# Layer norm, per-channel cross-batch attention and NF4 gated feed-forward layer

A Trainium2 kernel in raw Bass, and a series of changes to it. Each change is traced through the code, then its result is given.

The kernel normalises four batches of `x`, keeps them transposed in SBUF as fp16 high and low parts, and turns NF4 weight codes into weights one unit at a time. Phase 1 walks `NT` column tiles of eight chunks `q`: the sync engine loads codes and stores results to `inter_scr`, the scalar engine forms table lines and Silu, the vector engine takes maxima, dequantises and multiplies, Pool splits values into high and low parts, and the tensor engine transposes and multiplies. At chunks 6 and 7 of the loop tiles, Pool builds `xf`, from which the scalar and vector engines form batch-pair products in `part` for a softmax over the batches. Phase 2 reads the stored values back, applies the down weights, mixes the batches and adds `x`. Order between engines comes from hand-written semaphores with cumulative counts, such as 32 on `code_in` per weight unit and one on `inter_made` per chunk.

## The inputs

The reference program's inputs, by name, type and shape:

~~~text
L0_attn_x: float32 [4, 1024, 1024]
L0_ffn_gate_codes: int32 [2752, 1024]
L0_ffn_gate_scales: float32 [2752, 16]
L0_ffn_up_codes: int32 [2752, 1024]
L0_ffn_up_scales: float32 [2752, 16]
L0_ffn_down_codes: int32 [1024, 2752]
L0_ffn_down_scales: float32 [1024, 43]
~~~

## The kernel

This version passes the check below. Parts that the changes do not touch are left out, as marked.

~~~python
from contextlib import ExitStack
import numpy as np
import concourse.bass as bass
from concourse import mybir
ALU = mybir.AluOpType
ACT = mybir.ActivationFunctionType
AX = mybir.AxisListType
F32 = mybir.dt.float32
F16 = mybir.dt.float16
BF16 = mybir.dt.bfloat16
I32 = mybir.dt.int32
RMAX = bass.bass_isa.ReduceOp.max
P = 128
EPS = 1e-5
NF4 = [-1.0, -0.6961928009986877, -0.5250730514526367, -0.39491748809814453, -0.28444138169288635,
       -0.18477343022823334, -0.09105003625154495, 0.0, 0.07958029955625534, 0.16093020141124725,
       0.24611230194568634, 0.33791524171829224, 0.44070982933044434, 0.5626170039176941, 0.7229568362236023, 1.0]
def nf4_lines():
    f = np.float32
    def near(v, n):
        v = f(v)
        out, up, down = [v], v, v
        for _ in range(n):
            up, down = np.nextafter(up, f(9)), np.nextafter(down, f(-9))
            out += [up, down]
        return out
    def line(k, sign):
        v0, v1 = f(sign * NF4[k]), f(sign * NF4[k + 1])
        slope = float(v1) - float(v0)
        offset = float(v0) - slope * (k - 7)
        for a in near(slope, 8):
            for b in near(offset, 24):
                if (f(np.float64(a) * (k - 7) + np.float64(b)) == v0
                        and f(np.float64(a) * (k - 6) + np.float64(b)) == v1):
                    return float(a), float(b)
        raise AssertionError(k)
    return [line(k, 1.0) for k in (8, 10, 12, 14)], [(float(f(NF4[6])), 0.0)] + [line(k, -1.0) for k in (4, 2, 0)]
def build(nc, x, gate_codes, gate_scales, up_codes, up_scales, down_codes, down_scales, out):
    NB, C, H = x.shape
    I = gate_codes.shape[0]
    QB = 64
    NQ = C // P
    CH = NB * P
    KT = H // P
    FT = I // P
    REST = I - FT * P
    NT = FT + 1
    HALF = H // 2
    GB = H // QB
    DB = I // QB
    NU = 3 * FT + 2
    assert REST == QB and NB == 4 and KT == 8 and NQ == 8 and FT % 2 == 1
    XS, WS = 10, 8
    IS = 7
    pos_lines, neg_lines = nf4_lines()
    inter_scr = nc.dram_tensor("inter_scr", [NQ, NB, P, 2, NT * P], F16, kind="Internal").ap()
    wd_scr = nc.dram_tensor("wd_scr", [2, P, NT, 2, HALF], F16, kind="Internal").ap()
    prob_scr_t = nc.dram_tensor("prob_scr", [17, H], F32, kind="Internal")
    prob_scr = prob_scr_t.ap()
    with ExitStack() as ctx:
        def sb(name, shape, dt):
            return ctx.enter_context(nc.sbuf_tensor(name, shape, dt))
        def sem(name):
            return ctx.enter_context(nc.semaphore(name))
        big = sb("big", [P, NQ * 2 * KT * CH], F16)
        XT = big[:, :].rearrange("p (q s k t) -> p q s k t", q=NQ, s=2, k=KT)
        ARENA_KB = 68
        arena = sb("arena", [P, ARENA_KB * 256], F32)
        def carve(kb, size_kb, dt=F32):
            v = arena[:, int(kb * 256):int((kb + size_kb) * 256)]
            return v if dt == F32 else v.bitcast(dt)
# ... lines 72 to 131 left out
        ps = ctx.enter_context(nc.psum_tensor("ps", [P, 8, 512], F32))
# ... lines 133 to 191 left out
        def unit(i, a):
            return 2 + 3 * i + a
        def kind_of(i, a):
            if isinstance(i, int) and i == FT - 1:
                return [("last", FT), ("down", FT - 1), ("down_last", FT)][a]
            return [("gate", i + 1), ("up", i + 1), ("down", i)][a]
        def attend_chunk(att, par, q):
            return None if att is None or q < 6 else 2 * par + q - 6
        def phase1(eng, tile, done_first=None):
            tile(0, 0, None)
            tile(1, 1, None)
            with eng.Fori(1, KT + 1) as pr:
                tile(pr * 2, 0, pr - 1)
                tile(pr * 2 + 1, 1, pr - 1)
            for i in range(2 * KT + 2, FT + 1):
                tile(i, i % 2, None)
        def is_first(i):
            return isinstance(i, int) and i < 2
        block = ctx.enter_context(nc.Block())
        @block.sync
        def _(sp):
# ... lines 213 to 216 left out
            sp.dma_start(s_d[:, :, :], down_scales.rearrange("(t p) b -> p t b", p=P)).then_inc(scales_in, 16)
            def load_codes(w, kind, t):
                if not (isinstance(w, int) and w == 0):
                    sp.wait_ge(u_made, w)
                if kind in ("gate", "up"):
                    src = gate_codes if kind == "gate" else up_codes
                    for a in (0, 64):
                        sp.dma_start(codes[a:a + 64, :], src[bass.ds(t * P + a, 64), :]).then_inc(code_in, 16)
                elif kind == "last":
                    sp.dma_start(codes[0:REST, :], gate_codes[FT * P:I, :]).then_inc(code_in, 16)
                    sp.dma_start(codes[REST:P, :], up_codes[FT * P:I, :]).then_inc(code_in, 16)
                else:
                    n = P if kind == "down" else REST
                    dst = codes[:, 0:KT * n].rearrange("p (t c) -> p t c", c=n)
                    src = down_codes.rearrange("(t p) i -> p t i", p=P)
                    for a in (4, 0):
                        sp.dma_start(dst[:, a:a + 4, :], src[:, a:a + 4, bass.ds(t * P, n)]).then_inc(code_in, 16)
            def load_x(q, n):
                if not (isinstance(q, int) and q == 0):
                    sp.wait_ge(xt_done, q * 4 + (n - 3))
                sp.dma_start(x_ring[n], x[n, bass.ds(q * P, P), :]).then_inc(x_in[n], 16)
            load_codes(0, "gate", 0)
            for n in range(NB):
                load_x(0, n)
            load_codes(1, "up", 0)
            load_codes(2, "gate", 1)
            with sp.Fori(1, NQ) as q:
                for n in range(NB):
                    load_x(q, n)
            def store_wd(i, t, kind):
                w = unit(i, 2) if kind == "down" and not (isinstance(i, int) and i == FT - 1) else unit(i, t - FT + 2)
                rows = P if kind == "down" else REST
                sp.wait_ge(tp_evac, w * 2 + 2)
                for hh in (0, 1):
                    sp.dma_start(wd_scr[hh, 0:rows, bass.ds(t, 1), :, :].rearrange("p o s h -> p (o s) h"),
                                 wd_stage[0:rows, :, hh * HALF:(hh + 1) * HALF]).then_inc(wd_out, 16)
            def tile(i, par, att):
                last = isinstance(i, int) and i == FT
                for q in range(NQ):
                    if not last and q == 1:
                        load_codes(unit(i, 1), *kind_of(i, 1))
                    if not last and q == 3:
                        load_codes(unit(i, 2), *kind_of(i, 2))
                    if not (isinstance(i, int) and i >= FT - 1) and q == 5:
                        nxt = i + 1
                        load_codes(unit(nxt, 0), *kind_of(nxt, 0))
                    if isinstance(i, int) and i == FT - 1 and q == 5:
                        store_wd(i, FT - 1, "down")
                    if not last and q == 7:
                        k, t = kind_of(i, 2)
                        store_wd(i, t, k)
                    sp.wait_ge(ihl_made, (i * NQ + q) * 2 + 2)
                    rows = slice(REST, P) if last else slice(0, P)
                    n_rows = REST if last else P
                    for s in (1, 0):
                        sp.dma_start(
                            inter_scr[q, :, 0:n_rows, s, bass.ds(i * P, P)].rearrange("n p t -> p n t"),
                            inter_hl[q % 2][rows, s, :].rearrange("p (n t) -> p n t", n=NB),
                        ).then_inc(inter_out[q % 2], 16)
                    if isinstance(i, int) and i == FT - 2 and q == 7:
                        sp.wait_ge(pt_evac, 1)
                        sp.dma_start(prob_scr[:, :], prob_t).then_inc(prob_out, 16)
                    if last:
                        load_wd(q)
            per = XT.shape[2] * XT.shape[3] * CH // (2 * HALF)
            pieces = {0: [(0, 0, 8)], 1: [(0, 8, 16)], 2: [(0, 16, NT)], 3: [(1, 0, 10)], 5: [(1, 10, NT)]}
            def load_wd(q):
# ... lines 284 to 297 left out
            def load_inter(e, q, n):
                s = (e * NQ + q) * NB + n
                if not (isinstance(q, int) and s < 2):
                    sp.wait_ge(y_done, s - 1)
                dst = it_sb[n % 2]
                src = inter_scr[bass.ds(q, 1), n, :, :, :].rearrange("o p s c -> (o p) s c")
                sp.dma_start(dst[:, :, 0:FT, :].rearrange("p s k t -> p s (k t)"), src[:, :, 0:FT * P]).then_inc(it_in[n % 2], 16)
                sp.dma_start(dst[0:REST, :, FT, :], src[0:REST, :, FT * P:NT * P]).then_inc(it_in[n % 2], 16)
            def load_x2(e, q, b):
                if not (isinstance(q, int) and e == 0 and q < 2):
                    sp.wait_ge(o_made, (e * NQ + q - 1) * NB)
                sp.dma_start(x2[b], x[:, bass.ds(q * P, P), e * HALF:(e + 1) * HALF].rearrange("n p h -> p n h")).then_inc(x2_in[b], 16)
            def load_prob(e):
                src = bass.AP(prob_scr_t, e * HALF, [[0, P], [H, 16], [1, HALF]])
                sp.dma_start(prob_b, src).then_inc(pb_in, 16)
            def store_out(e, q, n):
                s = (e * NQ + q) * NB + n
                sp.wait_ge(o_made, s + 1)
                sp.dma_start(out[n, bass.ds(q * P, P), e * HALF:(e + 1) * HALF], o_sb[n % 2]).then_inc(o_out[n % 2], 16)
# ... lines 317 to 321 left out
            def half(e, q, b, final=False):
                for n in range(NB):
                    if n == 0 and not final:
                        load_x2(e, q + 1, 1 - b)
                    if n < 2:
                        load_inter(e, q, n + 2)
                    elif not final:
                        load_inter(e, q + 1, n - 2)
                    store_out(e, q, n)
# ... lines 331 to 338 left out
                half(e, 1, 1)
                with sp.Fori(1, NQ // 2 - 1) as pr:
                    half(e, pr * 2, 0)
                    half(e, pr * 2 + 1, 1)
                half(e, NQ - 2, 0)
                half(e, NQ - 1, 1, final=True)
            for b in (0, 1):
                sp.wait_ge(o_out[b], 16 * NQ * NB)
        @block.gpsimd
        def _(pool):
            g = nc.gpsimd
            g.memset(id32[:], 0.0).then_inc(idents, 1)
            g.memset(zero[:, :], 0.0).then_inc(idents, 1)
            pool.wait_ge(idents, 2)
            g.affine_select(out=id32[:], in_=id32[:], compare_op=ALU.not_equal, fill=1.0, base=0,
                            pattern=[[-1, P]], channel_multiplier=1).then_inc(idents, 1)
            pool.wait_ge(idents, 3)
            g.tensor_copy(id16[:], id32[:]).then_inc(idents, 1)
            def hilo(w, n=1024):
                pool.wait_ge(w_made, w + 1)
                if not (isinstance(w, int) and w == 0):
                    pool.wait_ge(tp_done, w)
                g.tensor_tensor(w_hl[:, 0, 0:n], w_f[:, 0:n], zero[:, 0:1].to_broadcast([P, n]), ALU.add).then_inc(hilo_made, 1)
                pool.wait_ge(hilo_made, w * 2 + 1)
                g.tensor_tensor(w_hl[:, 1, 0:n], w_f[:, 0:n], w_hl[:, 0, 0:n], ALU.subtract).then_inc(hilo_made, 1)
            pool.wait_ge(prep, 10)
            g.partition_all_reduce(f_all[:, :], f_part[:, :], P, RMAX).then_inc(f_red, 1)
            hilo(0)
            hilo(1)
            def size(i, a):
                return KT * REST if kind_of(i, a)[0] == "down_last" else 1024
            def tile(i, par, att):
                last = isinstance(i, int) and i == FT
                rows = slice(REST, P) if last else slice(0, P)
                for q in range(NQ):
                    if not last and q in (1, 3, 5):
                        a = q // 2
                        hilo(unit(i, a), size(i, a))
                    j = attend_chunk(att, par, q)
                    if j is not None:
                        c = att * 4 + j
                        if j == 0:
                            pool.wait_ge(pair_made, att + 1)
                        else:
                            pool.wait_ge(ttr_done, c * 6)
                            pool.wait_ge(sq_done, c * 4)
                        v = [XT[:, 2 * j:2 * j + 2, s, bass.ds(att, 1), :].rearrange("p q o t -> p q (o t)") for s in (0, 1)]
                        g.tensor_tensor(xf.rearrange("p (q t) -> p q t", q=2), v[0], v[1], ALU.add).then_inc(xf_made, 1)
                    k = i * NQ + q
                    if last and q == 0:
                        pool.wait_ge(ihl_made, k * 2)
                    pool.wait_ge(inter_made, k + 1)
                    if not (isinstance(k, int) and k < 2):
                        pool.wait_ge(inter_out[q % 2], (i * 4 + q // 2) * 32)
                    hi, lo = inter_hl[q % 2][rows, 0, :], inter_hl[q % 2][rows, 1, :]
                    src = inter_f[q % 2][rows, :]
                    g.tensor_tensor(hi, src, zero[rows, 0:1].to_broadcast([rows.stop - rows.start, CH]), ALU.add).then_inc(ihl_made, 1)
                    pool.wait_ge(ihl_made, k * 2 + 1)
                    g.tensor_tensor(lo, src, hi, ALU.subtract).then_inc(ihl_made, 1)
            phase1(pool, tile)
            pool.wait_ge(ihl_made, NT * NQ * 2)
            def half(e, q, b):
                for n in range(NB):
                    s = (e * NQ + q) * NB + n
                    pool.wait_ge(sg_made, s + 1)
                    if not (isinstance(s, int) and s < 2):
                        pool.wait_ge(o_out[n % 2], (e * NQ + q) * 32 + (n // 2) * 16)
                    g.tensor_tensor(o_sb[n % 2], sg[n % 2], x2[b][:, n, :], ALU.add).then_inc(o_made, 1)
            for e in (0, 1):
                half(e, 0, 0)
                half(e, 1, 1)
                with pool.Fori(1, NQ // 2) as pr:
                    half(e, pr * 2, 0)
                    half(e, pr * 2 + 1, 1)
        @block.scalar
        def _(act):
            a_ = nc.scalar
            def line_set(w, second, n=1024):
                first = isinstance(w, int) and w == 0
                for j, (slope, offset) in enumerate(neg_lines if second else pos_lines):
                    c = (3 if second else 0) + j - 1
                    if j == 0:
                        if not second:
                            act.wait_ge(u_made, w + 1)
                            if not first:
                                act.wait_ge(w_made, w)
                        dst = acc_n if second else acc_p
                    else:
                        if c >= 2:
                            act.wait_ge(max_done, w * 6 + c - 1)
                        dst = ring[c % 2]
                    if second and j == 0:
                        a_.activation(dst[:, 0:n], u_sb[:, 0:n], ACT.Relu, scale=slope).then_inc(lines, 1)
                    else:
                        a_.activation(dst[:, 0:n], u_sb[:, 0:n], ACT.Copy, bias=offset, scale=slope).then_inc(lines, 1)
            for w in (0, 1):
                line_set(w, False)
                line_set(w, True)
            act.wait_ge(consts, 1)
            def x_batch(q, h, first=False, final=False):
                b = q * 2 + h
                if not final:
                    act.wait_ge(mv_done, b * 2 + 2)
                    if not first:
                        act.wait_ge(newton, b * 5)
                    vin = mvt[:, :, 1]
                    a_.activation(y[:, 0:2], vin, ACT.Sqrt, bias=eps_t[:, 0:1], scale=2.0 ** (-2 * XS)).then_inc(root, 1)
                if not first:
                    pq, ph = (q, 0) if h else (q - 1, 1)
                    for j in (0, 1):
                        n = 2 * ph + j
                        if not (isinstance(pq, int) and pq * 4 + n == 0):
                            act.wait_ge(fenced, pq * 4 + n)
                        act.wait_ge(xt_done, pq * 4 + n + 1)
                        a_.activation(fence[:, 0:1], eps_t[:, 0:1], ACT.Copy).then_inc(fenced, 1)
                        dst = XT[:, bass.ds(pq, 1), 0, :, n * P:(n + 1) * P].rearrange("p o k t -> p (o k) t")
                        a_.activation(dst, xp[n % 2], ACT.Copy).then_inc(x_hi, 1)
            x_batch(0, 0, first=True)
            x_batch(0, 1)
            with act.Fori(1, NQ) as q:
                x_batch(q, 0)
                x_batch(q, 1)
            x_batch(NQ, 0, final=True)
            def tile(i, par, att):
                last = isinstance(i, int) and i == FT
                for q in range(NQ):
                    if not last and q < 6:
                        a = q // 2
                        n = KT * REST if kind_of(i, a)[0] == "down_last" else 1024
                        line_set(unit(i, a), q % 2 == 1, n)
                    j = attend_chunk(att, par, q)
                    if j is not None:
                        act.wait_ge(xf_made, att * 4 + j + 1)
                        if j == 0:
                            act.wait_ge(pair_made, att + 1)
                        v = xf.rearrange("p (q n t) -> p q n t", q=2, n=NB)
                        for n in range(NB):
                            at = [0, 4, 7, 9][n]
                            if n:
                                act.wait_ge(sq_done, (att * 4 + j) * 4 + n)
                            a_.activation(junk_a[:, :].rearrange("p (q t) -> p q t", q=2), v[:, :, n, :], ACT.Square,
                                                accum_out=part[:, at, j:j + 1]).then_inc(sq_done, 1)
                    if isinstance(i, int) and i == FT - 3 and q == 6:
                        act.wait_ge(soft2, 2 * NB)
                        a_.activation(sc[:, :, 0:16], sc[:, :, 0:16], ACT.Exp, scale=2.0 ** (-2 * XS) / float(H) ** 0.5).then_inc(expd, 1)
                    k = i * NQ + q
                    act.wait_ge(g_done, k + 1)
                    if not (isinstance(k, int) and k < 2):
                        act.wait_ge(inter_made, k - 1)
                    src = ps[0:REST, q % 2, :] if last else ps[:, q % 2, :]
                    dst = sil[q % 2][REST:P, :] if last else sil[q % 2]
                    scale = gb_cur[0:REST, par:par + 1] if last else gb_cur[:, par:par + 1]
                    if q == 0:
                        act.wait_ge(gb_made, i + 1)
                    a_.activation(dst, src, ACT.Silu, scale=scale).then_inc(silu_done, 1)
            phase1(act, tile)
            def half(e, q, b):
                for n in range(NB):
                    s = (e * NQ + q) * NB + n
                    act.wait_ge(ffn_made, s + 1)
                    if not (isinstance(s, int) and s < 1):
                        act.wait_ge(sg_made, s)
                    a_.activation(gate2, ffn, ACT.Silu).then_inc(g2_made, 1)
            for e in (0, 1):
                half(e, 0, 0)
                half(e, 1, 1)
                with act.Fori(1, NQ // 2) as pr:
                    half(e, pr * 2, 0)
                    half(e, pr * 2 + 1, 1)
        @block.vector
        def _(dve):
            v_ = nc.vector
            v_.memset(part[:, :, :], 0.0).then_inc(pair_made, 1)
            v_.memset(eps_t[:, :], EPS * 2.0 ** (-2 * XS)).then_inc(consts, 1)
            steps = [0]
            def step(ins, wait=True):
                ins.then_inc(prep, 1)
                steps[0] += 1
                if wait:
                    dve.wait_ge(prep, steps[0])
            dve.wait_ge(scales_in, 16 * 5)
            step(v_.tensor_reduce(mx[:, 0:NT], s_g[:, :, :], AX.X, ALU.max, apply_absolute_value=True), False)
            step(v_.tensor_reduce(mx[:, NT:NT + FT], s_u[:, :, :], AX.X, ALU.max, apply_absolute_value=True), False)
            step(v_.tensor_reduce(mx[:, 2 * NT:], s_d[:, :, :], AX.X, ALU.max, apply_absolute_value=True))
            step(v_.tensor_copy(mx[:, 2 * NT - 1:2 * NT], mx[:, NT - 1:NT]))
# ... lines 524 to 526 left out
            step(v_.reciprocal(inv[:, :], mx[:, :]))
            step(v_.tensor_scalar(inv[:, :], inv[:, :], 2.0 ** WS, None, ALU.mult))
            step(v_.tensor_tensor(gu_prod[:, :], mx[:, 0:NT], mx[:, NT:2 * NT], ALU.mult))
            step(v_.tensor_reduce(f_part[:, :], gu_prod[:, :], AX.X, ALU.max))
            step(v_.tensor_tensor(s_g[:, :, :], s_g[:, :, :], inv[:, 0:NT].unsqueeze(2).to_broadcast([P, NT, GB]), ALU.mult), False)
            step(v_.tensor_tensor(s_u[:, :, :], s_u[:, :, :], inv[:, NT:NT + FT].unsqueeze(2).to_broadcast([P, FT, GB]), ALU.mult), False)
            step(v_.tensor_tensor(s_d[:, :, :], s_d[:, :, :], inv[:, 2 * NT:].unsqueeze(2).to_broadcast([P, KT, DB]), ALU.mult), False)
            step(v_.tensor_scalar(gate_back[:, :], mx[:, 0:NT], 2.0 ** (-XS - WS), None, ALU.mult))
            dve.wait_ge(f_red, 1)
            step(v_.reciprocal(f_inv[:, :], f_all[:, :]))
            step(v_.tensor_scalar(up_back[:, :], mx[:, NT:2 * NT], f_inv[:, 0:1], 2.0 ** (-XS - WS - IS), ALU.mult, ALU.mult), False)
            step(v_.tensor_scalar(sc[:, :, 16:17].rearrange("p t o -> p (t o)"), mx[:, 2 * NT:], f_all[:, 0:1], 2.0 ** (IS - WS), ALU.mult, ALU.mult))
            def shift(w, n=1024):
                dve.wait_ge(code_in, w * 32 + 32)
                if not (isinstance(w, int) and w == 0):
                    dve.wait_ge(lines, w * 8)
                v_.tensor_scalar(u_sb[:, 0:n], codes[:, 0:n], -7.0, None, ALU.add).then_inc(u_made, 1)
            def maxima(w, second, n=1024):
                acc = acc_n if second else acc_p
                for j in (1, 2, 3):
                    c = (3 if second else 0) + j - 1
                    dve.wait_ge(lines, w * 8 + (4 if second else 0) + j + 1)
                    if j > 1:
                        dve.wait_ge(max_done, w * 6 + c)
                    v_.tensor_tensor(acc[:, 0:n], acc[:, 0:n], ring[c % 2][:, 0:n], ALU.max).then_inc(max_done, 1)
            def dequant(w, kind, t, n=1024):
# ... lines 553 to 555 left out
                if not (isinstance(w, int) and w == 0):
                    dve.wait_ge(hilo_made, w * 2)
                if kind in ("gate", "up", "last"):
                    tab = s_u if kind == "up" else s_g
                    s = tab[:, bass.ds(t, 1), :].rearrange("p o b -> p (o b)")
                    shape, split = [P, GB, QB], "p (b c) -> p b c"
                    v_.tensor_tensor(w_f[:, :].rearrange(split, c=QB), acc_p[:, :].rearrange(split, c=QB),
                                     s.unsqueeze(2).to_broadcast(shape), ALU.mult).then_inc(w_made, 1)
                else:
                    nb = n // KT // QB
# ... lines 566 to 584 left out
            for w, kind in ((0, "gate"), (1, "up")):
# ... lines 586 to 589 left out
                evacuate(w, kind, 0)
            v_.tensor_scalar(gb_cur[:, 0:1], gate_back[:, 0:1], 1.0, None, ALU.mult).then_inc(gb_made, 1)
            def x_lo_part(q, h):
                for j in (0, 1):
                    n = 2 * h + j
                    dve.wait_ge(x_hi, q * 4 + n + 1)
                    hi, lo = [XT[:, bass.ds(q, 1), s, :, n * P:(n + 1) * P].rearrange("p o k t -> p (o k) t") for s in (0, 1)]
                    v_.tensor_tensor(lo, xp[n % 2], hi, ALU.subtract).then_inc(x_lo, 1)
            def x_batch(q, h, first=False):
                b = q * 2 + h
                for j in (0, 1):
                    n = 2 * h + j
                    dve.wait_ge(x_in[n], q * 16 + 16)
                    for m in (0, 1):
                        v_.bn_stats(st[:, j, 6 * m:6 * m + 6], x_ring[n][:, m * 512:(m + 1) * 512]).then_inc(bn_done, 1)
                dve.wait_ge(bn_done, b * 4 + 4)
                v_.tensor_scalar(fence[:, 1:2], eps_t[:, 0:1], 1.0, None, ALU.mult)
                for j in (0, 1):
                    v_.bn_aggr(mvt[:, j, :], st[:, j, :]).then_inc(mv_done, 1)
                if not first:
                    x_lo_part(*((q, 0) if h else (q - 1, 1)))
                vin = mvt[:, :, 1]
                dve.wait_ge(mv_done, b * 2 + 2)
                v_.tensor_scalar(y[:, 2:4], vin, EPS, 2.0 ** (-2 * XS), ALU.add, ALU.mult).then_inc(newton, 1)
                dve.wait_ge(root, b + 1)
                v_.reciprocal(y[:, 4:6], y[:, 0:2]).then_inc(newton, 1)
                dve.wait_ge(newton, b * 5 + 2)
                v_.tensor_tensor(y[:, 4:6], y[:, 4:6], y[:, 2:4], ALU.mult).then_inc(newton, 1)
                dve.wait_ge(newton, b * 5 + 3)
                v_.tensor_tensor(y[:, 6:8], y[:, 4:6], y[:, 0:2], ALU.add).then_inc(newton, 1)
                dve.wait_ge(newton, b * 5 + 4)
                v_.tensor_scalar(y[:, 6:8], y[:, 6:8], 0.5, None, ALU.mult).then_inc(newton, 1)
                dve.wait_ge(newton, b * 5 + 5)
                v_.reciprocal(y[:, 8:10], y[:, 6:8]).then_inc(rstd_made, 1)
                dve.wait_ge(rstd_made, b + 1)
                v_.tensor_scalar(rstd[:, bass.ds(b * 2, 2)], y[:, 8:10], 1.0, None, ALU.mult)
                v_.tensor_scalar(mean[:, bass.ds(b * 2, 2)], mvt[:, :, 0], 1.0, None, ALU.mult)
                for j in (0, 1):
                    n = 2 * h + j
                    v_.tensor_scalar(x_ring[n], x_ring[n], mvt[:, j, 0:1], y[:, 8 + j:9 + j], ALU.subtract, ALU.mult).then_inc(xn_ready, 1)
            x_batch(0, 0, first=True)
            x_batch(0, 1)
            with dve.Fori(1, NQ) as q:
                x_batch(q, 0)
                x_batch(q, 1)
            x_lo_part(NQ - 1, 1)
            PAIRS = [(n, m) for n in range(NB) for m in range(n, NB)]
            def softmax():
                c = [0]
                def st_(ins):
                    c[0] += 1
                    ins.then_inc(soft, 1)
                    dve.wait_ge(soft, c[0])
                dve.wait_ge(pair_made, KT + 1)
                at = 0
                for n in range(NB):
                    k = NB - n
                    st_(v_.tensor_copy(sc[:, :, 4 * n + n:4 * n + 4], pair[:, :, at:at + k]))
                    if k > 1:
                        st_(v_.tensor_copy(sc[:, :, 4 * (n + 1) + n:4 * (NB - 1) + n + 1:4], pair[:, :, at + 1:at + k]))
                    at += k
                s3 = [sc[:, :, 4 * n:4 * n + 4] for n in range(NB)]
                for n in range(NB):
                    v_.tensor_reduce(mxs[:, :, n:n + 1], s3[n], AX.X, ALU.max).then_inc(soft2, 1)
                dve.wait_ge(soft2, NB)
                for n in range(NB):
                    v_.tensor_tensor(s3[n], s3[n], mxs[:, :, n:n + 1].to_broadcast([P, KT, NB]), ALU.subtract).then_inc(soft2, 1)
                dve.wait_ge(soft2, 2 * NB)
            def softmax_end():
                dve.wait_ge(expd, 1)
                s3 = [sc[:, :, 4 * n:4 * n + 4] for n in range(NB)]
                for n in range(NB):
                    v_.tensor_reduce(mxs[:, :, n:n + 1], s3[n], AX.X, ALU.add).then_inc(soft2, 1)
                dve.wait_ge(soft2, 3 * NB)
                v_.reciprocal(mxs[:, :, :], mxs[:, :, :]).then_inc(soft2, 1)
                dve.wait_ge(soft2, 3 * NB + 1)
                for n in range(NB):
                    v_.tensor_tensor(s3[n], s3[n], mxs[:, :, n:n + 1].to_broadcast([P, KT, NB]), ALU.mult).then_inc(soft2, 1)
                dve.wait_ge(soft2, 4 * NB + 1)
                diag = sc[:, :, 0:16:5]
                v_.tensor_scalar(diag, diag, 1.0, None, ALU.add).then_inc(soft2, 1)
                dve.wait_ge(soft2, 4 * NB + 2)
                v_.tensor_scalar(sc[:, :, 0:16], sc[:, :, 0:16], 2.0 ** -XS, None, ALU.mult).then_inc(soft2, 1)
            def tile(i, par, att):
                last = isinstance(i, int) and i == FT
                rows = slice(REST, P) if last else slice(0, P)
                for q in range(NQ):
                    if not last and q < 6:
                        a = q // 2
                        kind, t = kind_of(i, a)
                        n = KT * REST if kind == "down_last" else 1024
                        maxima(unit(i, a), q % 2 == 1, n)
                        if q % 2:
                            if a < 2:
                                shift(unit(i, a + 1), KT * REST if kind_of(i, a + 1)[0] == "down_last" else 1024)
                            elif not (isinstance(i, int) and i == FT - 1):
                                shift(unit(i, 3))
                            dequant(unit(i, a), kind, t, n)
                    j = attend_chunk(att, par, q)
                    if j is not None:
                        dve.wait_ge(xf_made, att * 4 + j + 1)
                        xv = xf.rearrange("p (q n t) -> p q n t", q=2, n=NB)
                        done = 0
                        for at, (n, m) in enumerate(PAIRS):
                            if n != m:
                                if done:
                                    dve.wait_ge(ttr_done, (att * 4 + j) * 6 + done)
                                done += 1
                                v_.tensor_tensor_reduce(
                                    junk_v[:, :].rearrange("p (q t) -> p q t", q=2), xv[:, :, n, :], xv[:, :, m, :], 1.0, 0.0,
                                    ALU.mult, ALU.add, part[:, at, j:j + 1]).then_inc(ttr_done, 1)
                        if j == 3:
                            dve.wait_ge(ttr_done, att * 24 + 24)
                            dve.wait_ge(sq_done, att * 16 + 16)
                            v_.tensor_reduce(pair[:, bass.ds(att, 1), :].rearrange("p o c -> p (o c)"), part[:, :, :], AX.X, ALU.add).then_inc(pair_made, 1)
                    if isinstance(i, int) and i == FT - 3:
                        if q == 6:
                            softmax()
                        if q == 7:
                            softmax_end()
                    if isinstance(i, int) and i == FT - 2 and q == 6:
                        dve.wait_ge(pt_done, 1)
                        v_.tensor_copy(prob_t, ps[0:17, 6:8, :].rearrange("p b c -> p (b c)")).then_inc(pt_evac, 1)
                    if not last and q == 7:
                        v_.tensor_scalar(gb_cur[:, 1 - par:2 - par], gate_back[:, bass.ds(i + 1, 1)], 1.0, None, ALU.mult).then_inc(gb_made, 1)
                    if not last and q in (3, 5, 7):
                        a = q // 2 - 1
                        kind, t = kind_of(i, a)
                        d = None if kind not in ("down", "down_last") else t
                        evacuate(unit(i, a), kind, 1 - par, d)
                    k = i * NQ + q
                    dve.wait_ge(silu_done, k + 1)
                    if last:
                        dve.wait_ge(g_done, k + 1)
                    else:
                        dve.wait_ge(up_done, k + 1)
                    if not (isinstance(k, int) and k < 2):
                        dve.wait_ge(ihl_made, (k - 1) * 2)
                    src = ps[rows, q % 2, :] if last else ps[:, 2 + q % 2, :]
                    v_.scalar_tensor_tensor(inter_f[q % 2][rows, :], src, up_back[rows, bass.ds(i, 1)],
                                            sil[q % 2][rows, :], ALU.mult, ALU.mult).then_inc(inter_made, 1)
            phase1(dve, tile)
            dve.wait_ge(e_in, 16)
            def half(e, q, b):
                qq = e * NQ + q
                dve.wait_ge(x2_in[b], (qq // 2 if isinstance(qq, int) else pr_uses(e, q)) * 16 + 16)
                if not (isinstance(qq, int) and qq == 0):
                    dve.wait_ge(msg_step, qq * NB * 7)
                for m in range(NB):
                    v_.tensor_scalar(xn2[:, m, :], x2[b][:, m, :], mean[:, bass.ds(q * 4 + m, 1)],
                                     rstd[:, bass.ds(q * 4 + m, 1)], ALU.subtract, ALU.mult).then_inc(xn2_made, 1)
                for n in range(NB):
                    s = qq * NB + n
                    base = s * 7
                    if not (isinstance(s, int) and s == 0):
                        dve.wait_ge(sg_made, s)
                    for m in range(NB):
                        dve.wait_ge(xn2_made, qq * NB + m + 1)
                        if m >= 2:
                            dve.wait_ge(msg_step, base + 2 * m - 1)
                        v_.tensor_tensor(msg if m == 0 else prod, prob_b[:, 4 * n + m, :], xn2[:, m, :], ALU.mult).then_inc(msg_step, 1)
                        if m > 0:
                            dve.wait_ge(msg_step, base + 2 * m)
                            v_.tensor_tensor(msg, msg, prod, ALU.add).then_inc(msg_step, 1)
                    dve.wait_ge(y_done, s + 1)
                    if not (isinstance(s, int) and s == 0):
                        dve.wait_ge(g2_made, s)
                    v_.tensor_tensor(ffn, ps[:, n, :], e_b[:, e * HALF:(e + 1) * HALF], ALU.mult).then_inc(ffn_made, 1)
                    dve.wait_ge(g2_made, s + 1)
                    dve.wait_ge(msg_step, base + 7)
                    if not (isinstance(s, int) and s < 2):
                        dve.wait_ge(o_made, s - 1)
                    v_.tensor_tensor(sg[n % 2], msg, gate2, ALU.mult).then_inc(sg_made, 1)
            def pr_uses(e, q):
                raise AssertionError
# ... lines 765 to 773 left out
        def _(pe):
            t_ = nc.tensor
            pe.wait_ge(idents, 4)
            def transpose_unit(w, kind):
                pe.wait_ge(hilo_made, w * 2 + 2)
                if not (isinstance(w, int) and w == 0):
                    pe.wait_ge(tp_evac, w * 2)
                n = REST if kind == "down_last" else P
                for s in (0, 1):
                    for k in range(KT):
                        ins = t_.transpose(tp[s][0:n, k * P:(k + 1) * P], w_hl[:, s, k * n:(k + 1) * n], id16[:, :])
                ins.then_inc(tp_done, 1)
            transpose_unit(0, "gate")
            transpose_unit(1, "up")
            def transpose_x(q, n):
                pe.wait_ge(xn_ready, q * 4 + n + 1)
                if not (isinstance(q, int) and q * 4 + n < 2):
                    pe.wait_ge(x_lo, q * 4 + n - 1)
                for k in range(KT):
                    ins = t_.transpose(xp[n % 2][:, k, :], x_ring[n][:, k * P:(k + 1) * P], id32[:, :])
                ins.then_inc(xt_done, 1)
            for n in range(NB):
                transpose_x(0, n)
# ... lines 797 to 799 left out
            TERMS = [(0, 0), (0, 1), (1, 0)]
            def tile(i, par, att):
                last = isinstance(i, int) and i == FT
                for q in range(NQ):
                    k_ = i * NQ + q
                    if q == 0:
                        if isinstance(i, int) and i == 0:
                            pe.wait_ge(tp_evac, 4)
                            pe.wait_ge(x_hi, NQ * NB)
                            pe.wait_ge(x_lo, NQ * NB)
                        else:
                            pe.wait_ge(tp_evac, 2 * unit(FT - 1, 0) + 2 if last else i * 6 + 2)
                    if not (isinstance(k_, int) and k_ < 2):
                        pe.wait_ge(silu_done, k_ - 1)
                        if last:
                            pe.wait_ge(inter_made, k_ - 1)
                    for k in range(KT):
                        for a, b in TERMS:
                            ins = t_.matmul(ps[:, q % 2, :], w_t[:, par, 0, a, k, :], XT[:, q, b, k, :],
                                            start=(k == 0 and (a, b) == TERMS[0]), stop=(k == KT - 1 and (a, b) == TERMS[-1]))
                    ins.then_inc(g_done, 1)
                    if not last:
                        if not (isinstance(k_, int) and k_ < 2):
                            pe.wait_ge(inter_made, k_ - 1)
                        for k in range(KT):
                            for a, b in TERMS:
                                ins = t_.matmul(ps[:, 2 + q % 2, :], w_t[:, par, 1, a, k, :], XT[:, q, b, k, :],
                                                start=(k == 0 and (a, b) == TERMS[0]), stop=(k == KT - 1 and (a, b) == TERMS[-1]))
                        ins.then_inc(up_done, 1)
                        if q in (2, 4, 6):
                            a = q // 2 - 1
                            transpose_unit(unit(i, a), kind_of(i, a)[0])
                    if isinstance(i, int) and i == FT - 2 and q == 3:
                        pe.wait_ge(soft2, 4 * NB + 3)
                        for t in range(KT):
                            ins = t_.transpose(ps[0:17, 6 + t // 4, (t % 4) * P:(t % 4 + 1) * P], sc[:, t, :], id32[:, :])
                        ins.then_inc(pt_done, 1)
# ... lines 837 to 839 left out
            def half(e, q, uses):
                for n in range(NB):
                    s = (e * NQ + q) * NB + n
                    pe.wait_ge(it_in[n % 2], (uses + n // 2) * 32 + 32)
                    if not (isinstance(s, int) and s < NB):
                        pe.wait_ge(ffn_made, s - NB + 1)
                    for k in range(NT):
                        r = P if k < FT else REST
                        for a, b in TERMS:
                            ins = t_.matmul(ps[:, n, :], it_sb[n % 2][0:r, a, k, :], wd_sb[0:r, e, k, b, :],
                                            start=(k == 0 and (a, b) == TERMS[0]), stop=(k == NT - 1 and (a, b) == TERMS[-1]))
                    ins.then_inc(y_done, 1)
# ... lines 852 to 856 left out
_INS = ['L0_attn_x', 'L0_ffn_gate_codes', 'L0_ffn_gate_scales', 'L0_ffn_up_codes', 'L0_ffn_up_scales',
        'L0_ffn_down_codes', 'L0_ffn_down_scales']
def kernel(**inputs):
# ... lines 860 to 865 left out
    for name in _INS:
        a = _np.ascontiguousarray(inputs[name])
        arrays[f"in_{name}"] = a
        args.append(nc.dram_tensor(f"in_{name}", a.shape, _mybir.dt.from_np(a.dtype), kind="ExternalInput").ap())
    shape = arrays["in_L0_attn_x"].shape
    out = nc.dram_tensor("out_0", shape, _mybir.dt.float32, kind="ExternalOutput").ap()
# ... lines 872 to 875 left out
~~~

## The check

Each version is built for the chip and then run in the instruction-level simulator with its race detector on. The run must end, and the outputs must be finite and agree with the reference within bounds. A version can fail by a data race (a PSUM bank conflict among them), a semaphore race, a deadlock, NaN or inf, wrong values, a read of memory that it has not written, or a refusal by the build. The simulator fills memory that was never written with NaN and refuses most reads of bytes that still belong to an earlier tile.

## Change 1, to the kernel above

~~~diff
--- before.py
+++ after.py
@@ -377,11 +377,8 @@
                     j = attend_chunk(att, par, q)
                     if j is not None:
                         c = att * 4 + j
-                        if j == 0:
-                            pool.wait_ge(pair_made, att + 1)
-                        else:
-                            pool.wait_ge(ttr_done, c * 6)
-                            pool.wait_ge(sq_done, c * 4)
+                        pool.wait_ge(ttr_done, c)
+                        pool.wait_ge(sq_done, c)
                         v = [XT[:, 2 * j:2 * j + 2, s, bass.ds(att, 1), :].rearrange("p q o t -> p q (o t)") for s in (0, 1)]
                         g.tensor_tensor(xf.rearrange("p (q t) -> p q t", q=2), v[0], v[1], ALU.add).then_inc(xf_made, 1)
                     k = i * NQ + q
@@ -470,7 +467,7 @@
                     if j is not None:
                         act.wait_ge(xf_made, att * 4 + j + 1)
                         if j == 0:
-                            act.wait_ge(pair_made, att + 1)
+                            act.wait_ge(pair_made, att)
                         v = xf.rearrange("p (q n t) -> p q n t", q=2, n=NB)
                         for n in range(NB):
                             at = [0, 4, 7, 9][n]
@@ -508,7 +505,6 @@
         @block.vector
         def _(dve):
             v_ = nc.vector
-            v_.memset(part[:, :, :], 0.0).then_inc(pair_made, 1)
             v_.memset(eps_t[:, :], EPS * 2.0 ** (-2 * XS)).then_inc(consts, 1)
             steps = [0]
             def step(ins, wait=True):
@@ -640,7 +636,7 @@
                     c[0] += 1
                     ins.then_inc(soft, 1)
                     dve.wait_ge(soft, c[0])
-                dve.wait_ge(pair_made, KT + 1)
+                dve.wait_ge(pair_made, KT)
                 at = 0
                 for n in range(NB):
                     k = NB - n
~~~

The change drops the `part` memset with its `pair_made` increment, lowers the other `pair_made` thresholds by one, and makes Pool wait for `ttr_done` and `sq_done` at `c` before each `xf` write. Two things are to be checked: whether every read of the previous chunk's `xf` is ordered before Pool overwrites it, and whether every `part` element that the `pair` reduction reads has been written.

Each chunk of `xf` is read by six `tensor_tensor_reduce` on the vector engine and four `ACT.Square` on the scalar engine, so `ttr_done` and `sq_done` gain 6 and 4 per chunk. A threshold of `c` alone does not cover those reads. After each `xf` write, however, Pool passes `pool.wait_ge(inter_made, k + 1)` before it reaches the next chunk. The vector engine raises `inter_made` behind that chunk's six reduces and behind `dve.wait_ge(silu_done, k + 1)`; the Silu stands behind the four Squares. The Trainium skill ("PSUM — Partial Sum Buffer") states that both queues are strict FIFO, so every read is over.

In `part`, the scalar engine writes rows 0, 4, 7 and 9, the vector engine rows 1, 2, 3, 5, 6 and 8, each for `j` 0 to 3. The old memset ran once for eight pairs, so these outputs overwrite. The reduction waits for 24 more on `ttr_done` and 16 more on `sq_done`, all forty writes. `pair_made` now counts reductions alone, and `att` and `KT` match that count.

Verdict: it passes the check.

Result: the version passed the check.

## Change 2, to the kernel above

~~~diff
--- before.py
+++ after.py
@@ -377,11 +377,8 @@
                     j = attend_chunk(att, par, q)
                     if j is not None:
                         c = att * 4 + j
-                        if j == 0:
-                            pool.wait_ge(pair_made, att + 1)
-                        else:
-                            pool.wait_ge(ttr_done, c * 6)
-                            pool.wait_ge(sq_done, c * 4)
+                        pool.wait_ge(ttr_done, c * 6)
+                        pool.wait_ge(sq_done, c * 4)
                         v = [XT[:, 2 * j:2 * j + 2, s, bass.ds(att, 1), :].rearrange("p q o t -> p q (o t)") for s in (0, 1)]
                         g.tensor_tensor(xf.rearrange("p (q t) -> p q t", q=2), v[0], v[1], ALU.add).then_inc(xf_made, 1)
                     k = i * NQ + q
~~~

The change makes Pool wait for `ttr_done` at `c * 6` and `sq_done` at `c * 4` before every `xf` write, in place of `pair_made` when `j == 0`. Two things are to be checked: whether those counts cover every read of the previous chunk's `xf` across a pair boundary, and whether `part` stays ordered between its reduction and the next pair's writes without Pool's `pair_made` wait.

A chunk raises `ttr_done` by 6, one for each pair with `n != m`, and `sq_done` by 4, one for each Square. These ten instructions are the readers of `xf`. With `c = att * 4 + j`, the thresholds `c * 6` and `c * 4` are the totals of all chunks before `c`. At a pair boundary `j` is 0 and they become 24 and 16 per finished pair, which includes the chunk with `j == 3`. Those chunks' `xf` was written earlier, so the counts are reachable, and for `c` 0 both are zero.

Pool never touches `part`. The scalar engine keeps `act.wait_ge(pair_made, att + 1)`: one for the memset and one for each of `att` reductions, so its next writes follow the last reduction. The vector engine reduces in its own strict FIFO queue. Before its next pair it runs a tile's `maxima`, whose `dve.wait_ge(max_done, w * 6 + c)` waits for vector instructions issued after the reduction. Both writers of `part` therefore stay behind it.

Verdict: it passes the check.

Result: the version passed the check.

## Change 3, on top of change 2

~~~diff
--- before.py
+++ after.py
@@ -252,6 +252,8 @@
                                  wd_stage[0:rows, :, hh * HALF:(hh + 1) * HALF]).then_inc(wd_out, 16)
             def tile(i, par, att):
                 last = isinstance(i, int) and i == FT
+                if is_first(i) and i == 0:
+                    load_codes(2, "gate", 1)
                 for q in range(NQ):
                     if not last and q == 1:
                         load_codes(unit(i, 1), *kind_of(i, 1))
@@ -377,8 +379,8 @@
                     j = attend_chunk(att, par, q)
                     if j is not None:
                         c = att * 4 + j
-                        pool.wait_ge(ttr_done, c * 6)
-                        pool.wait_ge(sq_done, c * 4)
+                        pool.wait_ge(ttr_done, c)
+                        pool.wait_ge(sq_done, c)
                         v = [XT[:, 2 * j:2 * j + 2, s, bass.ds(att, 1), :].rearrange("p q o t -> p q (o t)") for s in (0, 1)]
                         g.tensor_tensor(xf.rearrange("p (q t) -> p q t", q=2), v[0], v[1], ALU.add).then_inc(xf_made, 1)
                     k = i * NQ + q
~~~

The change adds a `load_codes(2, "gate", 1)` call at the start of the sync engine's first tile and lowers Pool's thresholds on `ttr_done` and `sq_done` to `c`. Two things are to be checked: whether all reads of the previous chunk's `xf` are ordered before Pool rewrites it, and whether `code_in` at `w * 32 + 32` still means that `codes` holds unit `w`.

Pool waits for only `c` on both counters, while a chunk adds 6 and 4. Before the next `xf` write it has also passed `pool.wait_ge(inter_made, k + 1)`. The vector engine raises that behind the chunk's six reduces and behind `silu_done`, and the scalar engine's Silu stands behind its four Squares. Both queues are strict FIFO, so `xf` is safe.

Each `load_codes` call issues two DMAs of 16. Units 0, 1 and 2 are loaded before the tiles, which brings `code_in` to 96. The added call loads unit 2 again and brings it to 128. In tile 0 at `q` 1 the vector engine runs `shift` for `unit(0, 1)`, which is 3, and its threshold `w * 32 + 32` is 128. That count now stands without unit 3's load.

Unit 3's own `load_codes(unit(i, 1), *kind_of(i, 1))` waits for `u_made` 3, which ends with the shift of unit 2. So its DMA writes `codes[a:a + 64, :]` with nothing ordering it against the read of `codes` by the shift of unit 3.

Verdict: it fails with a data race.

Result: the version failed with a data race.

~~~text
RaceCondition: Single-core race (core 0)
WRITE(arena) without proper synchronization with prior op READ(arena) which is DVE instruction #355, but this WRITE is only synchronized with DVE instructions through #351. The current op is SDMA packets on HWDGE queue of SP (qSPDynamicHW) engines 0,1,2,3,4,5,6,7,8,9,10,11,12,13,14,15 (#47 on engine 0).
Prior Instruction I-3547 : DVE TensorScalarPtr wait:S[lines]>=24 out=[dt.float32@arena_set+1024:[[17408, 128], [1, 1024]]] in=[dt.int32@arena_set:[[17408, 128], [1, 1024]], -7] op0=AluOpType.add reverse0=False op1=AluOpType.bypass reverse1=False apply_transpose=False is_tensor_scalar_addr=False is_scalar_tensor_tensor=False is_tensor_tensor_scan=False negate_second_output=False  update:S[u_made]++1
[cut]
~~~

## Change 4, on top of change 1

~~~diff
--- before.py
+++ after.py
@@ -252,6 +252,8 @@
                                  wd_stage[0:rows, :, hh * HALF:(hh + 1) * HALF]).then_inc(wd_out, 16)
             def tile(i, par, att):
                 last = isinstance(i, int) and i == FT
+                if is_first(i) and i == 0:
+                    load_codes(2, "gate", 1)
                 for q in range(NQ):
                     if not last and q == 1:
                         load_codes(unit(i, 1), *kind_of(i, 1))
@@ -268,7 +270,7 @@
                     sp.wait_ge(ihl_made, (i * NQ + q) * 2 + 2)
                     rows = slice(REST, P) if last else slice(0, P)
                     n_rows = REST if last else P
-                    for s in (1, 0):
+                    for s in (0, 1):
                         sp.dma_start(
                             inter_scr[q, :, 0:n_rows, s, bass.ds(i * P, P)].rearrange("n p t -> p n t"),
                             inter_hl[q % 2][rows, s, :].rearrange("p (n t) -> p n t", n=NB),
@@ -377,8 +379,8 @@
                     j = attend_chunk(att, par, q)
                     if j is not None:
                         c = att * 4 + j
-                        pool.wait_ge(ttr_done, c)
-                        pool.wait_ge(sq_done, c)
+                        pool.wait_ge(ttr_done, c * 6)
+                        pool.wait_ge(sq_done, c * 4)
                         v = [XT[:, 2 * j:2 * j + 2, s, bass.ds(att, 1), :].rearrange("p q o t -> p q (o t)") for s in (0, 1)]
                         g.tensor_tensor(xf.rearrange("p (q t) -> p q t", q=2), v[0], v[1], ALU.add).then_inc(xf_made, 1)
                     k = i * NQ + q
~~~

The change adds a `load_codes(2, "gate", 1)` call in the first tile, swaps the order of the two `inter_scr` stores, and raises Pool's thresholds to `c * 6` and `c * 4`. Two things are to be checked: whether each unit's `code_in` threshold is reached only by that unit's own loads, and whether both halves of `inter_hl` are stored before `inter_out` lets Pool reuse the buffer.

`shift` accepts unit `w` once `code_in` reaches `w * 32 + 32`, and every `load_codes` call contributes two DMAs of 16. The sync engine still calls `load_codes(2, "gate", 1)` before its `Fori`, so 96 stands for units 0 to 2. The call added to tile 0 repeats unit 2 and makes 128. Unit 3, `unit(0, 1)`, needs exactly 128, so its shift at `q` 1 is released by the repeated load. It then waits only for `lines` 24. The load that truly belongs to unit 3 waits for `u_made` 3, raised by unit 2's shift. Between its DMA into `codes` and unit 3's shift reading `codes` there is no semaphore in either direction.

For `inter_hl`, `sp.wait_ge(ihl_made, (i * NQ + q) * 2 + 2)` precedes both stores, and each adds 16 to `inter_out[q % 2]`. Pool's `(i * 4 + q // 2) * 32` asks for both stores of every earlier use, so their order is free. `c * 6` and `c * 4` equal the reads of earlier chunks. The write into `codes` remains unordered.

Verdict: it fails with a data race.

Result: the version failed with a data race.

~~~text
RaceCondition: Single-core race (core 0)
WRITE(arena) without proper synchronization with prior op READ(arena) which is DVE instruction #354, but this WRITE is only synchronized with DVE instructions through #350. The current op is SDMA packets on HWDGE queue of SP (qSPDynamicHW) engines 0,1,2,3,4,5,6,7,8,9,10,11,12,13,14,15 (#47 on engine 0).
Prior Instruction I-3562 : DVE TensorScalarPtr wait:S[lines]>=24 out=[dt.float32@arena_set+1024:[[17408, 128], [1, 1024]]] in=[dt.int32@arena_set:[[17408, 128], [1, 1024]], -7] op0=AluOpType.add reverse0=False op1=AluOpType.bypass reverse1=False apply_transpose=False is_tensor_scalar_addr=False is_scalar_tensor_tensor=False is_tensor_tensor_scan=False negate_second_output=False  update:S[u_made]++1
[cut]
~~~

## Change 5, on top of change 1

~~~diff
--- before.py
+++ after.py
@@ -233,13 +233,12 @@
                         sp.dma_start(dst[:, a:a + 4, :], src[:, a:a + 4, bass.ds(t * P, n)]).then_inc(code_in, 16)
             def load_x(q, n):
                 if not (isinstance(q, int) and q == 0):
-                    sp.wait_ge(xt_done, q * 4 + (n - 3))
+                    sp.wait_ge(xt_done, (q - 1) * 4 + n + 1)
                 sp.dma_start(x_ring[n], x[n, bass.ds(q * P, P), :]).then_inc(x_in[n], 16)
             load_codes(0, "gate", 0)
             for n in range(NB):
                 load_x(0, n)
             load_codes(1, "up", 0)
-            load_codes(2, "gate", 1)
             with sp.Fori(1, NQ) as q:
                 for n in range(NB):
                     load_x(q, n)
@@ -252,6 +251,8 @@
                                  wd_stage[0:rows, :, hh * HALF:(hh + 1) * HALF]).then_inc(wd_out, 16)
             def tile(i, par, att):
                 last = isinstance(i, int) and i == FT
+                if is_first(i) and i == 0:
+                    load_codes(2, "gate", 1)
                 for q in range(NQ):
                     if not last and q == 1:
                         load_codes(unit(i, 1), *kind_of(i, 1))
@@ -268,7 +269,7 @@
                     sp.wait_ge(ihl_made, (i * NQ + q) * 2 + 2)
                     rows = slice(REST, P) if last else slice(0, P)
                     n_rows = REST if last else P
-                    for s in (1, 0):
+                    for s in (0, 1):
                         sp.dma_start(
                             inter_scr[q, :, 0:n_rows, s, bass.ds(i * P, P)].rearrange("n p t -> p n t"),
                             inter_hl[q % 2][rows, s, :].rearrange("p (n t) -> p n t", n=NB),
@@ -348,19 +349,24 @@
         def _(pool):
             g = nc.gpsimd
             g.memset(id32[:], 0.0).then_inc(idents, 1)
-            g.memset(zero[:, :], 0.0).then_inc(idents, 1)
-            pool.wait_ge(idents, 2)
+            pool.wait_ge(idents, 1)
             g.affine_select(out=id32[:], in_=id32[:], compare_op=ALU.not_equal, fill=1.0, base=0,
                             pattern=[[-1, P]], channel_multiplier=1).then_inc(idents, 1)
-            pool.wait_ge(idents, 3)
+            pool.wait_ge(idents, 2)
             g.tensor_copy(id16[:], id32[:]).then_inc(idents, 1)
+            def shift(w, n=1024):
+                pool.wait_ge(code_in, w * 32 + 32)
+                if not (isinstance(w, int) and w == 0):
+                    pool.wait_ge(lines, w * 8)
+                g.tensor_scalar(u_sb[:, 0:n], codes[:, 0:n], -7.0, 1.0, ALU.add, ALU.mult).then_inc(u_made, 1)
             def hilo(w, n=1024):
                 pool.wait_ge(w_made, w + 1)
                 if not (isinstance(w, int) and w == 0):
                     pool.wait_ge(tp_done, w)
-                g.tensor_tensor(w_hl[:, 0, 0:n], w_f[:, 0:n], zero[:, 0:1].to_broadcast([P, n]), ALU.add).then_inc(hilo_made, 1)
+                g.tensor_copy(w_hl[:, 0, 0:n], w_f[:, 0:n]).then_inc(hilo_made, 1)
                 pool.wait_ge(hilo_made, w * 2 + 1)
                 g.tensor_tensor(w_hl[:, 1, 0:n], w_f[:, 0:n], w_hl[:, 0, 0:n], ALU.subtract).then_inc(hilo_made, 1)
+            shift(0)
             pool.wait_ge(prep, 10)
             g.partition_all_reduce(f_all[:, :], f_part[:, :], P, RMAX).then_inc(f_red, 1)
             hilo(0)
@@ -377,8 +383,8 @@
                     j = attend_chunk(att, par, q)
                     if j is not None:
                         c = att * 4 + j
-                        pool.wait_ge(ttr_done, c)
-                        pool.wait_ge(sq_done, c)
+                        pool.wait_ge(ttr_done, c * 6)
+                        pool.wait_ge(sq_done, c * 4)
                         v = [XT[:, 2 * j:2 * j + 2, s, bass.ds(att, 1), :].rearrange("p q o t -> p q (o t)") for s in (0, 1)]
                         g.tensor_tensor(xf.rearrange("p (q t) -> p q t", q=2), v[0], v[1], ALU.add).then_inc(xf_made, 1)
                     k = i * NQ + q
~~~

The change moves unit 2's code load, adds `shift(0)` on Pool, drops the `zero` memset, reorders the `inter_scr` stores, and adjusts several waits. Two things are to be checked: whether the Pool setup brings `idents` to the tensor engine's threshold and leaves `zero` written for `tile`, and whether `u_sb` is written and `u_made` raised exactly once per unit.

Pool's setup now raises `idents` three times: `id32` memset, `affine_select`, `tensor_copy`. The tensor engine opens with `pe.wait_ge(idents, 4)` and would never pass. `zero` has lost its memset, yet `tile` still adds `zero[rows, 0:1]`. Both are faults, but the `tile` read needs matmuls, and a parked engine shows only when all work has stopped.

`shift(0)` is now issued on Pool, while the diff touches no line of the vector engine, whose `shift` keeps its `w == 0` case. Unit 0 is thus shifted twice. At `code_in` 32 Pool reads `codes` and raises `u_made` to 1. That releases `load_codes(1, "up", 0)`, whose first DMA overwrites `codes` rows 0 to 63 and takes `code_in` to 48.

The vector engine's own `shift(0)` waits only for `code_in` 32, and reads all of `codes` with no order after that DMA. The tensor engine's first task needs `hilo_made` 2, which descends from unit 0, so this read does not hang on it and comes before the other two faults.

Verdict: it fails with a data race.

Result: the version failed with a data race.

~~~text
RaceCondition: Single-core race (core 0)
READ(arena) without proper synchronization with prior op WRITE(arena) that updates code_in to 48, but this READ only waited on code_in >= 32. The prior op is SDMA packets on HWDGE queue of SP (qSPDynamicHW) engines 0,1,2,3,4,5,6,7,8,9,10,11,12,13,14,15 (#11 on engine 0).
Prior Instruction I-64 :  SP DMACopy wait:S[u_made]>=1 out=[dt.int32@arena_set:[[17408, 64], [1, 1024]]] in=[dt.int32@in_L0_ffn_up_codes_set:[[1024, 64], [1, 1024]]] queue=qSPDynamicHW mode=Copy oob_is_err=True cce_op=AluOpType.bypass single_packet=False ant_dge_precooked=False  update:S[code_in]+=16
[cut]
~~~

## Change 6, to the kernel above

~~~diff
--- before.py
+++ after.py
@@ -447,10 +447,8 @@
                     pq, ph = (q, 0) if h else (q - 1, 1)
                     for j in (0, 1):
                         n = 2 * ph + j
-                        if not (isinstance(pq, int) and pq * 4 + n == 0):
-                            act.wait_ge(fenced, pq * 4 + n)
                         act.wait_ge(xt_done, pq * 4 + n + 1)
-                        a_.activation(fence[:, 0:1], eps_t[:, 0:1], ACT.Copy).then_inc(fenced, 1)
+                        a_.activation(fence[:, 0:1], eps_t[:, 0:1], ACT.Copy)
                         dst = XT[:, bass.ds(pq, 1), 0, :, n * P:(n + 1) * P].rearrange("p o k t -> p (o k) t")
                         a_.activation(dst, xp[n % 2], ACT.Copy).then_inc(x_hi, 1)
             x_batch(0, 0, first=True)
@@ -470,7 +468,7 @@
                     if j is not None:
                         act.wait_ge(xf_made, att * 4 + j + 1)
                         if j == 0:
-                            act.wait_ge(pair_made, att + 1)
+                            act.wait_ge(pair_made, att)
                         v = xf.rearrange("p (q n t) -> p q n t", q=2, n=NB)
                         for n in range(NB):
                             at = [0, 4, 7, 9][n]
~~~

The change removes the `fenced` wait and increment around the scalar engine's `fence` writes and lowers that engine's `pair_made` threshold from `att + 1` to `att`. Two things are to be checked: whether the scalar engine's writes of `part` still follow the previous pair's reduction, and whether successive writes of `fence[:, 0:1]` need no ordering beyond the engine's own program order.

The memset still gives `pair_made` its first count, so `att` on the scalar engine covers one reduction fewer than before. That engine first waits for `xf_made` at `att * 4 + j + 1`, however. For `j` 0 Pool writes that `xf` only after `pool.wait_ge(pair_made, att + 1)`, the memset and all `att` reductions. The scalar engine's writes of `part` therefore follow the previous reduction.

In `x_batch(0, 1)` the scalar engine writes `fence[:, 0:1]` for `n` 0 and again for `n` 1. The first write no longer carries an increment. Before the second stands `act.wait_ge(xt_done, pq * 4 + n + 1)`, which is 2. The tensor engine raises that after `xn_ready` 2, which the vector engine reaches after `root` 1, the Sqrt of batch 0. That Sqrt precedes the first `fence` write, so the wait proves nothing about it.

The second write is thus issued with the first not known to be complete, and the detector requires that between two scalar-engine writes of the same bytes. Both store the same `eps_t` value, so the bytes are the same in either order; the detector's rule is broken all the same.

Verdict: it fails with a data race.

Result: the version failed with a data race.

~~~text
RaceCondition: Single-core race (core 0)
WRITE(fence) without proper synchronization with prior op WRITE(fence) which is Activation instruction #19, but this WRITE is only synchronized with Activation instructions through #17.
Prior Instruction I-2227 : ACT Activation wait:S[xt_done]>=1 out=[dt.float32@fence_set:[[2, 128], [1, 1]]] in=[dt.float32@eps_t_set:[[1, 128], [1, 1]], 0, 1, 0] func=ActivationFunctionType.Copy 
Current Instruction I-2230 : ACT Activation wait:S[xt_done]>=2 out=[dt.float32@fence_set:[[2, 128], [1, 1]]] in=[dt.float32@eps_t_set:[[1, 128], [1, 1]], 0, 1, 0] func=ActivationFunctionType.Copy 
~~~

## Change 7, on top of change 1

~~~diff
--- before.py
+++ after.py
@@ -377,8 +377,8 @@
                     j = attend_chunk(att, par, q)
                     if j is not None:
                         c = att * 4 + j
-                        pool.wait_ge(ttr_done, c)
-                        pool.wait_ge(sq_done, c)
+                        pool.wait_ge(ttr_done, c * 6)
+                        pool.wait_ge(sq_done, c * 4)
                         v = [XT[:, 2 * j:2 * j + 2, s, bass.ds(att, 1), :].rearrange("p q o t -> p q (o t)") for s in (0, 1)]
                         g.tensor_tensor(xf.rearrange("p (q t) -> p q t", q=2), v[0], v[1], ALU.add).then_inc(xf_made, 1)
                     k = i * NQ + q
~~~

The change raises Pool's thresholds before each `xf` write from `c` to `c * 6` on `ttr_done` and `c * 4` on `sq_done`. Two things are to be checked: whether the vector and scalar engines can reach those counts without first needing the `xf` chunk that Pool is holding back, and whether the counts cover every read of the previous chunk's `xf`.

`ttr_done` gains 6 and `sq_done` gains 4 per chunk, so `c * 6` and `c * 4` are what chunks 0 to `c - 1` deliver. For chunk `c - 1` the vector and scalar engines wait for `xf_made` at `c`, which Pool's earlier write gave. The scalar engine's extra `act.wait_ge(pair_made, att)` needs only the reductions of earlier pairs, since this version has no memset count. Pool has moreover passed `pool.wait_ge(inter_made, k + 1)` after its previous chunk. The vector engine raises that behind the six reduces and behind the Silu that follows the four Squares. The counts already stand when Pool asks, and no circle forms. For `c` 0 both thresholds are zero.

The readers of `xf` are the `tensor_tensor_reduce` calls for pairs with `n != m`, six of the ten in `PAIRS`, and the Squares for `n` 0 to 3. Every one carries its increment: `then_inc(ttr_done, 1)` or `then_inc(sq_done, 1)`. A total of `c * 6` and `c * 4` leaves no read of an earlier chunk open, including the step from `j` 3 to the next pair's `j` 0.

Verdict: it passes the check.

Result: the version passed the check.
